# Shared expert of the MoE phase reworked to take 256 tokens per unit, with its up and down projections interleaved

A Trainium2 kernel in Tile, reviewed for correctness before it was run.

## The reference

~~~python
import numpy as np
import jax
import jax.numpy as jnp
def _softmax(x, axis=-1):
    return jax.nn.softmax(x, axis=axis)
def _gelu(x):
    return jax.nn.gelu(x, approximate=True)
def _silu(x):
    return jax.nn.silu(x)
def _sigmoid(x):
    return jax.nn.sigmoid(x)
def _layernorm(x, axis=-1, eps=1e-05):
    m = jnp.mean(x, axis=axis, keepdims=True)
    v = jnp.var(x, axis=axis, keepdims=True)
    return (x - m) / jnp.sqrt(v + eps)
def _scatter_add(tgt, idx, src, axis=0):
    return tgt.at[idx].add(src)
def _segment_sum(src, seg, n):
    return jax.ops.segment_sum(src, seg, n)
kernel_name = 'mk_seq_postln_d1_jaxref_r4_e660eb'
def setup_inputs(seed: int=0):
    np.random.seed(seed)
    _w = jnp.asarray
    def _L0_attn_setup():
        import jax, jax.numpy as jnp
        import numpy as np
        import math
        EPS = 1e-05
        K = 4
        N = 16
        def _causal_depthwise_conv(x, w, b):
            c = x.shape[-1]
            y = jax.lax.conv_general_dilated(x, w, window_strides=(1,), padding=[(K - 1, 0)], dimension_numbers=('NWC', 'WIO', 'NWC'), feature_group_count=c)
            return y + b
        key = jax.random.key(seed)
        b, l, d = (1, 512, 256)
        di = 2 * d
        dt_rank = math.ceil(d / 16)
        ks = jax.random.split(key, 8)
        s = 0.02
        return {'x': jax.random.normal(ks[0], (b, l, d), jnp.float32), 'norm_scale': jnp.ones((d,), jnp.float32), 'w_in': jax.random.normal(ks[1], (d, 4 * d), jnp.float32) * s, 'conv_w': jax.random.normal(ks[2], (K, 1, di), jnp.float32) * 0.2, 'conv_b': jnp.zeros((di,), jnp.float32), 'A_log': jax.random.normal(ks[3], (di, N), jnp.float32) * 0.5, 'D': jax.random.normal(ks[4], (di,), jnp.float32) * 0.1, 'w_xproj': jax.random.normal(ks[5], (di, dt_rank + 2 * N), jnp.float32) * s, 'w_dt': jax.random.normal(ks[6], (dt_rank, di), jnp.float32) * s, 'b_dt': jnp.zeros((di,), jnp.float32), 'w_out': jax.random.normal(ks[7], (di, d), jnp.float32) * s}
    _L0_attn_in = _L0_attn_setup()
    def _L0_ffn_setup():
        import jax, jax.numpy as jnp
        import numpy as np
        D, H, O, E, TOPK = (256, 1024, 256, 8, 2)
        B, S = (4, 256)
        key = jax.random.key(seed)
        ks = jax.random.split(key, 12)
        std = 0.02
        return {'hidden_states': jax.random.normal(ks[0], (B, S, D), dtype=jnp.float32), 'norm_weight': jnp.ones((D,), dtype=jnp.float32), 'router_w': jax.random.normal(ks[1], (E, D), dtype=jnp.float32) * std, 'sw1': jax.random.normal(ks[2], (D, H), dtype=jnp.float32) * (1.0 / np.sqrt(D)), 'sb1': jnp.zeros((H,), dtype=jnp.float32), 'sw2': jax.random.normal(ks[3], (H, O), dtype=jnp.float32) * (1.0 / np.sqrt(H)), 'sb2': jnp.zeros((O,), dtype=jnp.float32), 'ew1': jax.random.normal(ks[4], (E, D, H), dtype=jnp.float32) * (1.0 / np.sqrt(D)), 'eb1': jnp.zeros((E, H), dtype=jnp.float32), 'ew2': jax.random.normal(ks[5], (E, H, O), dtype=jnp.float32) * (1.0 / np.sqrt(H)), 'eb2': jnp.zeros((E, O), dtype=jnp.float32)}
    _L0_ffn_in = _L0_ffn_setup()
    _d = {'L0_attn_x': _L0_attn_in['x'], 'L0_attn_norm_scale': _L0_attn_in['norm_scale'], 'L0_attn_w_in': _L0_attn_in['w_in'], 'L0_attn_conv_w': _L0_attn_in['conv_w'], 'L0_attn_conv_b': _L0_attn_in['conv_b'], 'L0_attn_A_log': _L0_attn_in['A_log'], 'L0_attn_D': _L0_attn_in['D'], 'L0_attn_w_xproj': _L0_attn_in['w_xproj'], 'L0_attn_w_dt': _L0_attn_in['w_dt'], 'L0_attn_b_dt': _L0_attn_in['b_dt'], 'L0_attn_w_out': _L0_attn_in['w_out'], 'L0_ffn_norm_weight': _L0_ffn_in['norm_weight'], 'L0_ffn_router_w': _L0_ffn_in['router_w'], 'L0_ffn_sw1': _L0_ffn_in['sw1'], 'L0_ffn_sb1': _L0_ffn_in['sb1'], 'L0_ffn_sw2': _L0_ffn_in['sw2'], 'L0_ffn_sb2': _L0_ffn_in['sb2'], 'L0_ffn_ew1': _L0_ffn_in['ew1'], 'L0_ffn_eb1': _L0_ffn_in['eb1'], 'L0_ffn_ew2': _L0_ffn_in['ew2'], 'L0_ffn_eb2': _L0_ffn_in['eb2']}
    _x0 = _d['L0_attn_x']
    _d['L0_attn_x'] = jax.random.normal(jax.random.fold_in(jax.random.key(seed), 1), (4, 1024, 256), dtype=_x0.dtype)
    del _x0
    return _d
def reference(L0_attn_x, L0_attn_norm_scale, L0_attn_w_in, L0_attn_conv_w, L0_attn_conv_b, L0_attn_A_log, L0_attn_D, L0_attn_w_xproj, L0_attn_w_dt, L0_attn_b_dt, L0_attn_w_out, L0_ffn_norm_weight, L0_ffn_router_w, L0_ffn_sw1, L0_ffn_sb1, L0_ffn_sw2, L0_ffn_sb2, L0_ffn_ew1, L0_ffn_eb1, L0_ffn_ew2, L0_ffn_eb2):
    def _L0_attn_ref(x, norm_scale, w_in, conv_w, conv_b, A_log, D, w_xproj, w_dt, b_dt, w_out):
        import jax, jax.numpy as jnp
        import numpy as np
        import math
        EPS = 1e-05
        K = 4
        N = 16
        def _causal_depthwise_conv(x, w, b):
            c = x.shape[-1]
            y = jax.lax.conv_general_dilated(x, w, window_strides=(1,), padding=[(K - 1, 0)], dimension_numbers=('NWC', 'WIO', 'NWC'), feature_group_count=c)
            return y + b
        dt_rank = w_dt.shape[0]
        h = x * jax.lax.rsqrt(jnp.mean(x * x, axis=-1, keepdims=True) + EPS) * norm_scale
        h = h @ w_in
        xs, res = jnp.split(h, 2, axis=-1)
        res = jax.nn.silu(res)
        xs = jax.nn.silu(_causal_depthwise_conv(xs, conv_w, conv_b))
        proj = xs @ w_xproj
        delta, B, C = jnp.split(proj, [dt_rank, dt_rank + N], axis=-1)
        delta = jax.nn.softplus(delta @ w_dt + b_dt)
        A = -jnp.exp(A_log)
        deltaA = jnp.exp(delta[..., None] * A)
        deltaBx = (delta * xs)[..., None] * B[:, :, None, :]
        def combine(e_i, e_j):
            a_i, b_i = e_i
            a_j, b_j = e_j
            return (a_i * a_j, a_j * b_i + b_j)
        _, ys = jax.lax.associative_scan(combine, (deltaA, deltaBx), axis=1)
        y = jnp.einsum('blcn,bln->blc', ys, C)
        out = (y + xs * D) * res
        return x + out @ w_out
    def _L0_ffn_ref(hidden_states, norm_weight, router_w, sw1, sb1, sw2, sb2, ew1, eb1, ew2, eb2):
        import jax, jax.numpy as jnp
        import numpy as np
        D, H, O, E, TOPK = (256, 1024, 256, 8, 2)
        B, S = (4, 256)
        b, s, d = hidden_states.shape
        var = jnp.mean(jnp.square(hidden_states), axis=-1, keepdims=True)
        normed = hidden_states * jax.lax.rsqrt(var + 1e-08) * norm_weight
        shared = jnp.maximum(normed @ sw1 + sb1, 0.0) @ sw2 + sb2
        flat = normed.reshape(-1, d)
        T = flat.shape[0]
        probs = jax.nn.sigmoid(flat @ router_w.T)
        scores, idx = jax.lax.top_k(probs, TOPK)
        w = scores / (jnp.sum(scores, axis=-1, keepdims=True) + 1e-06)
        comb = jnp.zeros((T, E), dtype=flat.dtype)
        comb = comb.at[jnp.arange(T)[:, None], idx].add(w)
        h = jnp.maximum(jnp.einsum('td,edh->teh', flat, ew1) + eb1[None, :, :], 0.0)
        eo = jnp.einsum('teh,eho->teo', h, ew2) + eb2[None, :, :]
        routed = jnp.einsum('teo,te->to', eo, comb)
        return shared + routed.reshape(b, s, -1)
    x = L0_attn_x
    x = _layernorm(x + _L0_attn_ref(x, L0_attn_norm_scale, L0_attn_w_in, L0_attn_conv_w, L0_attn_conv_b, L0_attn_A_log, L0_attn_D, L0_attn_w_xproj, L0_attn_w_dt, L0_attn_b_dt, L0_attn_w_out), axis=-1)
    x = _layernorm(x + _L0_ffn_ref(x, L0_ffn_norm_weight, L0_ffn_router_w, L0_ffn_sw1, L0_ffn_sb1, L0_ffn_sw2, L0_ffn_sb2, L0_ffn_ew1, L0_ffn_eb1, L0_ffn_ew2, L0_ffn_eb2), axis=-1)
    return x
_drawn_inputs = setup_inputs
def setup_inputs(seed=0):
    import zlib
    import numpy as np
    out = dict(_drawn_inputs(seed))
    spreads = {'L0_attn_norm_scale': (1.0, 0.6),
     'L0_attn_conv_b': (0.0, 0.8),
     'L0_attn_b_dt': (0.0, 0.8),
     'L0_ffn_norm_weight': (1.0, 0.2),
     'L0_ffn_sb1': (0.0, 0.1),
     'L0_ffn_sb2': (0.0, 0.1),
     'L0_ffn_eb1': (0.0, 0.1),
     'L0_ffn_eb2': (0.0, 0.1)}
    factors = {'L0_attn_w_in': 8.0,
     'L0_attn_conv_w': 8.0,
     'L0_attn_A_log': 8.0,
     'L0_attn_D': 8.0,
     'L0_attn_w_xproj': 8.0,
     'L0_attn_w_dt': 8.0,
     'L0_attn_w_out': 8.0}
    for name, (base, spread) in spreads.items():
        noise = np.random.default_rng([zlib.crc32(name.encode()), seed]).standard_normal(out[name].shape)
        drawn = base * np.exp(spread * noise) if base else spread * noise
        out[name] = jnp.asarray(drawn.astype(out[name].dtype))
    for name, factor in factors.items():
        out[name] = (out[name] * factor).astype(out[name].dtype)
    return out
~~~

## The kernel before

This version passed the check below.

Parts that the change does not touch are left out, as marked.

~~~python
from contextlib import ExitStack
import concourse.bass as bass
import concourse.tile as tile
from concourse import mybir
from concourse.masks import make_identity
from concourse._compat import with_exitstack
F32 = mybir.dt.float32
AF = mybir.ActivationFunctionType
ALU = mybir.AluOpType
AX = mybir.AxisListType
P = 128
NSEQ, SEQ, D = 4, 1024, 256
DI = 2 * D
N = 16
R = 16
K = 4
H = 1024
E = 8
TOPK = 2
CHUNKS = [(512, 512)] * NSEQ
LEN, FIRST = {}, {}
for _b, _lens in enumerate(CHUNKS):
    for _c, _len in enumerate(_lens):
        LEN[_b, _c], FIRST[_b, _c] = _len, sum(_lens[:_c])
MAXC = max(LEN.values())
KD = D // P
KB = DI // P
HB = H // P
QUAD = 32
NPROJ = 4 * QUAD
CW, CB, CD, CDT, CA = 0, K, K + 1, K + 2, K + 3
NCHAN = K + 3 + N
SHARED = E
BS = P
TOKENS = NSEQ * SEQ
CAP = TOKENS
BLOCKS, _so_far = {}, 0
for (_b, _c), _len in LEN.items():
    _rows = (_b * SEQ + FIRST[_b, _c] + _len) * TOPK // BS
    _goal = _rows + E // 2 if _rows == TOKENS * TOPK // BS else max(_rows - (E - 3 if not _so_far else E // 2), 0)
    BLOCKS[_b, _c], _so_far = _goal - _so_far, _goal
_sure = 0
for (_b, _c), _len in list(LEN.items())[:-1]:
    _rows = (_b * SEQ + FIRST[_b, _c] + _len) * TOPK // BS
    _sure = min(_sure + BLOCKS[_b, _c], max(_rows - (E - 1), 0))
AT_END = TOKENS * TOPK // BS + E - 1 - _sure
NB = max(AT_END, *BLOCKS.values())
WEIGHT, TOKEN, W = D, D + 1, D + 2
STRIDE = CAP + BS
NS = BS + E * STRIDE
# ... lines 51 to 71 left out
):
    nc = tc.nc
    const = ctx.enter_context(tc.tile_pool(name="const", bufs=1))
    small = ctx.enter_context(tc.tile_pool(name="small", bufs=2))
    one = ctx.enter_context(tc.tile_pool(name="one", bufs=1))
    two = ctx.enter_context(tc.tile_pool(name="two", bufs=2))
    wide = ctx.enter_context(tc.tile_pool(name="wide", bufs=3))
    hid = ctx.enter_context(tc.tile_pool(name="hid", bufs=4))
    dram = ctx.enter_context(tc.tile_pool(name="dram", bufs=2, space=bass.MemoryType.DRAM))
    ps_mix = ctx.enter_context(tc.tile_pool(name="ps_mix", bufs=3, space=bass.MemoryType.PSUM))
    ps_da = ctx.enter_context(tc.tile_pool(name="ps_da", bufs=2, space=bass.MemoryType.PSUM))
    ps_up = ctx.enter_context(tc.tile_pool(name="ps_up", bufs=2, space=bass.MemoryType.PSUM))
    ps_dn = ctx.enter_context(tc.tile_pool(name="ps_dn", bufs=1, space=bass.MemoryType.PSUM))
    def load_x(b, c):
        first, n = FIRST[b, c], LEN[b, c]
        t = two.tile([P, n // P, D], F32, tag="x", name=f"x_{b}_{c}", bufs=3)
        nc.sync.dma_start(t, x[b, first : first + n, :].rearrange("(t p) d -> p t d", p=P))
        return t
    first_x = load_x(0, 0)
    norms_sb = const.tile([P, 2, KD], F32, tag="norms", name="norms_sb")
    nc.sync.dma_start(norms_sb, norms)
    w_in_sb = const.tile([P, KD, 2 * DI], F32, tag="w_in", name="w_in_sb")
    for half in (slice(0, DI), slice(DI, 2 * DI)):
        nc.sync.dma_start(w_in_sb[:, :, half], w_in[:, half].rearrange("(k p) m -> p k m", p=P))
    chan_sb = const.tile([P, KB, NCHAN], F32, tag="chan", name="chan_sb")
    nc.sync.dma_start(chan_sb, chan.rearrange("(k p) m -> p k m", p=P))
    w_xp_sb = const.tile([P, KB, NPROJ], F32, tag="w_xp", name="w_xp_sb")
# ... lines 99 to 102 left out
    w_dt_sb = const.tile([R, DI], F32, tag="w_dt", name="w_dt_sb")
    nc.sync.dma_start(w_dt_sb, w_dt)
    w_out_sb = const.tile([P, KB, D], F32, tag="w_out", name="w_out_sb")
    nc.sync.dma_start(w_out_sb, w_out.rearrange("(k p) m -> p k m", p=P))
    router_sb = const.tile([P, KD, E], F32, tag="router", name="router_sb")
    nc.sync.dma_start(router_sb, router.rearrange("(k p) e -> p k e", p=P))
    b2_sb = const.tile([E + 1, D], F32, tag="b2", name="b2_sb")
    nc.sync.dma_start(b2_sb, b2)
    ident = const.tile([P, P], F32, tag="ident", name="ident")
    make_identity(nc, ident)
    pick = const.tile([P, QUAD], BF16, tag="pick", name="pick")
    picked = one.tile([P, QUAD], F32, tag="o", name="picked")
# ... lines 115 to 118 left out
    before = const.tile([P, E, E], F32, tag="before", name="before")
# ... lines 120 to 129 left out
    upper = const.tile([P, P], F32, tag="upper", name="upper")
    ones = const.tile([P, P], F32, tag="ones", name="ones")
# ... lines 132 to 136 left out
    )
    count = max(NB, CAP // BS + 1)
    steps_i = one.tile([P, count], I32, tag="o", name="steps_i")
    nc.gpsimd.iota(steps_i, pattern=[[1, count]], base=0, channel_multiplier=0)
    steps = const.tile([P, count], F32, tag="steps", name="steps")
    nc.vector.tensor_copy(steps, steps_i)
    starts = const.tile([P, E], F32, tag="starts", name="starts")
    nc.vector.tensor_scalar(starts, steps[:, 0:E], float(STRIDE), float(BS), ALU.mult, ALU.add)
    full_at = const.tile([P, CAP // BS + 1], F32, tag="full_at", name="full_at")
    nc.vector.tensor_scalar(full_at, steps[:, 0 : CAP // BS + 1], float(BS), None, ALU.mult)
    a_sb = chan_sb[:, :, CA : CA + N]
    nc.scalar.activation(a_sb, a_sb, AF.Exp)
    nc.vector.tensor_scalar(a_sb, a_sb, -1.0, None, ALU.mult)
    state = const.tile([P, KB, N], F32, tag="state", name="state")
    eps = const.tile([P, 1], F32, tag="eps", name="eps")
    nc.vector.memset(eps, 1e-5)
    halos = const.tile([P, 2, KB, K - 1], F32, tag="halo", name="halos")
    rows_of = dram.tile([NS, W], F32, tag="rows", name="rows", bufs=1)
    sums_of = dram.tile([P + TOKENS, D], F32, tag="sums", name="sums", bufs=1)
    empty = const.tile([P, W], F32, tag="empty", name="empty")
# ... lines 157 to 160 left out
    def fill():
        nc.sync.dma_start(rows_of[0:BS, :], empty)
        nc.sync.dma_start(sums_of[0:P, :], empty[:, 0:D])
    def rsqrt(v, name, engine=nc.gpsimd):
        shape = list(v.shape)
        y = small.tile(shape, F32, tag="root", name=f"root_{name}")
# ... lines 167 to 169 left out
        t = small.tile(shape, F32, tag="nt", name=f"nt_{name}")
# ... lines 171 to 176 left out
    def stats(src, mv, tiles, name):
        for t in range(tiles.start, tiles.stop):
            st = small.tile([P, 6], F32, tag="bnst", name=f"bnst_{name}_{t}")
            nc.vector.bn_stats(st, src[:, t, :])
            nc.vector.bn_aggr(mv[:, t, :], st)
    def to_channels(hn, which, dst, name):
        for k in range(KD):
            pt = ps_mix.tile([P, hn.shape[1] * P], F32, tag="mix", name=f"pt_{name}_{k}")
# ... lines 185 to 192 left out
    def scaled(src, scale, mean, dst, name):
        tiles = src.shape[1]
        shift = small.tile([P, tiles], F32, tag="shift", name=f"shift_{name}")
# ... lines 196 to 210 left out
    def front(b, c):
        s = f"{b}_{c}"
        TC, TT = LEN[b, c], LEN[b, c] // P
        x_sb = xs_in[b, c]
        alone = (b, c) == chunks[0]
        hn = two.tile([P, TT, D], F32, tag="rowset", name=f"hn1_{s}")
        ms = small.tile([P, TT], F32, tag="ms", name=f"ms_{s}")
# ... lines 218 to 232 left out
        hT = two.tile([P, KD, TC], F32, tag="hT", name=f"hT_{s}")
        yield from to_channels(hn, 0, hT, f"n1_{s}")
        yield
        def projected(m):
            pi = ps_mix.tile([P, TC], F32, tag="mix", name=f"pi_{s}_{m}")
# ... lines 238 to 243 left out
        def gate():
            res = one.tile([P, KB, TC], F32, tag="res", name=f"res_{s}")
# ... lines 246 to 253 left out
        xs = two.tile([P, KB, TC], F32, tag="xs", name=f"xs_{s}")
# ... lines 255 to 271 left out
        if c > 0:
            halo = halos[:, (c - 1) % 2]
            come = one.tile([P, KB, K - 1], F32, tag="come", name=f"come_{s}")
            part = one.tile([P, KB, K - 1], F32, tag="come1", name=f"come1_{s}")
# ... lines 276 to 295 left out
        pp = ps_mix.tile([NPROJ, TC], F32, tag="mix", name=f"pp_{s}")
# ... lines 297 to 300 left out
        parts = two.tile([NPROJ, TC], BF16, tag="parts", name=f"parts_{s}")
        yield
        low_rank = one.tile([2 * QUAD if alone else R, TC], F32, tag="proj", name=f"proj_{s}")
# ... lines 304 to 308 left out
        left = ps_mix.tile([NPROJ, TC], F32, tag="mix", name=f"left_{s}")
# ... lines 310 to 315 left out
        delta = two.tile([P, KB, TC], F32, tag="delta", name=f"delta_{s}")
        y = two.tile([P, KB, TC], F32, tag="y", name=f"y_{s}")
        for k in range(KB):
            pz = ps_mix.tile([P, TC], F32, tag="mix", name=f"pz_{s}_{k}")
# ... lines 320 to 325 left out
            e = two.tile([P, TC], F32, tag="e", name=f"e_{s}_{k}")
# ... lines 327 to 337 left out
            u = ps_mix.tile([P, TC], F32, tag="mix", name=f"u_{s}_{k}")
# ... lines 339 to 356 left out
    def over_partitions(step, row):
        b, c, n = step
        TC = LEN[b, c]
        pb = ps_mix.tile([P, TC], F32, tag="mix", name=f"pb_{b}_{c}_{row}")
# ... lines 361 to 365 left out
    def inputs(step, pb):
# ... lines 367 to 369 left out
        copy = two.tile([P, TC], F32, tag="b", name=f"b_{b}_{c}_{n}")
        nc.scalar.copy(copy, pb)
        hs = wide.tile([P, KB, TC], F32, tag="s", name=f"hs_{b}_{c}_{n}")
        nc.vector.tensor_tensor(
# ... lines 374 to 376 left out
        for k in range(on_pool, KB):
            nc.gpsimd.tensor_tensor(hs[:, k, :], xs[:, k, :], copy, ALU.mult)
        return hs
    by_token, scaled_inputs = [], []
    def turned():
        xs, TT = scans[chunks[0]][0], LEN[chunks[0]] // P
        low_rank = by_token.pop()
        pt = ps_up.tile([P, TT, 2 * QUAD], F32, tag="up", name="low_rank_T")
        for t in range(TT):
            nc.tensor.transpose(
                pt[:, t, :], low_rank[:, t * P : (t + 1) * P], ident[0 : 2 * QUAD, 0 : 2 * QUAD]
            )
        B_T = const.tile([P, TT, N], F32, tag="B_T", name="B_T_sb")
        nc.scalar.copy(B_T, pt[:, :, QUAD : QUAD + N])
        x_T = two.tile([P, TT, DI], F32, tag="w2", name="x_T")
        by_token.extend((x_T, B_T))
        for k in range(KB):
            pt = ps_up.tile([P, TT, P], F32, tag="up", name=f"x_T_{k}")
            for t in range(TT):
                nc.tensor.transpose(pt[:, t, :], xs[:, k, t * P : (t + 1) * P], ident)
            nc.scalar.copy(x_T[:, :, k * P : (k + 1) * P], pt)
            if k % 2:
                yield
    def diagonal(step):
        n, TT = step[2], LEN[chunks[0]] // P
        d = two.tile([P, TT, P], F32, tag="w1", name=f"diagonal_{n}")
        shape = [P, TT, P]
# ... lines 404 to 406 left out
        )
        return d
    def products(step, d):
        n, TT = step[2], LEN[chunks[0]] // P
        for k in range(KB):
            pool, tag = (ps_dn, "dn") if (n * KB + k) % 3 == 2 else (ps_up, "up")
            pu = pool.tile([P, TT, P], F32, tag=tag, name=f"in_{n}_{k}")
            for t in range(TT):
                nc.tensor.matmul(
                    pu[:, t, :], lhsT=by_token[0][:, t, k * P : (k + 1) * P], rhs=d[:, t, :],
                    start=True, stop=True,
                )
            scaled_inputs.append(pu.rearrange("p t j -> p (t j)"))
            yield
    def by_pe(step):
        return step[0:2] == chunks[0] and step[2] >= 3
    def scan(step, hs, of):
        b, c, n = step
        delta, TC = scans[b, c][1], LEN[b, c]
        for k in of:
            if by_pe(step):
                da = hid.tile([P, TC], F32, tag="h", name=f"da_{b}_{c}_{n}_{k}")
            else:
                da = ps_da.tile([P, TC], F32, tag="da", name=f"da_{b}_{c}_{n}_{k}")
# ... lines 431 to 433 left out
            nc.vector.tensor_tensor_scan(
                hs[:, k, :], da, scaled_inputs.pop(0) if by_pe(step) else hs[:, k, :], 0.0 if c == 0 else state[:, k, n : n + 1],
                ALU.mult, ALU.add,
            )
    def keep(step, hs):
        b, c, n = step
        if c + 1 < len(CHUNKS[b]):
            nc.scalar.copy(state[:, :, n : n + 1], hs[:, :, LEN[b, c] - 1 : LEN[b, c]])
    def outputs(step, hs, pb):
        b, c, n = step
        y = scans[b, c][2]
        nc.vector.tensor_tensor(hs, hs, pb.unsqueeze(1).to_broadcast([P, KB, LEN[b, c]]), ALU.mult)
        nc.gpsimd.tensor_tensor(y, y, hs, ALU.add)
    def turns(of):
        def wait(halves, quarters):
            for _ in range(quarters if of in chunks[-2:] else halves):
                yield
        return wait
    def tail(b, c):
        s = f"{b}_{c}"
        TC, TT = LEN[b, c], LEN[b, c] // P
        at = P + b * SEQ + FIRST[b, c]
        own_sums = sums_of[at : at + TC, :]
        wait = turns((b, c))
        x_sb, res, y = xs_in.pop((b, c)), gates.pop((b, c)), scans.pop((b, c))[2]
        if (b, c) == chunks[-1]:
            for k in range(KB):
                nc.vector.tensor_tensor(y[:, k, :], y[:, k, :], res[:, k, :], ALU.mult)
        else:
            nc.gpsimd.tensor_tensor(y, y, res, ALU.mult)
            yield from wait(3, 6)
        summed = two.tile([P, TT, D], F32, tag="rowset", name=f"summed_{s}")
        mv = small.tile([P, TT, 2], F32, tag="mv", name=f"mv_{s}")
        for half in range(2):
            po = ps_mix.tile([P, TT // 2, D], F32, tag="mix", name=f"po_{s}_{half}")
            for i in range(TT // 2):
                t = half * TT // 2 + i
                for k in range(KB):
                    ins = nc.tensor.matmul(
                        po[:, i, :], lhsT=y[:, k, t * P : (t + 1) * P], rhs=w_out_sb[:, k, :],
                        start=(k == 0), stop=(k == KB - 1),
                    )
                    if i == k == 0:
                        tc.keep_in_program_order(ins)
            yield from wait(1, 2)
            two_of = slice(half * TT // 2, (half + 1) * TT // 2)
            nc.vector.scalar_tensor_tensor(
                summed[:, two_of, :], x_sb[:, two_of, :], 2.0, po, ALU.mult, ALU.add
            )
            stats(summed, mv, two_of, s)
            yield from wait(1, 0)
        var = small.tile([P, 2, TT], F32, tag="var", name=f"var_{s}")
        nc.gpsimd.tensor_scalar(var[:, 0, :], mv[:, :, 1], 1.0, 1e-5, ALU.mult, ALU.add)
        nc.gpsimd.tensor_scalar(var[:, 1, :], var[:, 0, :], 1e-8, 0.0, ALU.mult, ALU.add)
        nc.gpsimd.tensor_tensor(var[:, 1, :], var[:, 1, :], mv[:, :, 1], ALU.add)
        rstd = rsqrt(var, f"l1_{s}")
        yield from wait(3, 6)
        hn = one.tile([P, TT, W], F32, tag="hn2", name=f"hn2_{s}")
        nc.gpsimd.iota(
            hn[:, :, TOKEN : TOKEN + 1].bitcast(I32), pattern=[[P, TT], [1, 1]],
            base=at, channel_multiplier=1,
        )
        scaled(summed, rstd[:, 1, :], mv[:, :, 0], hn, f"n2_{s}")
        yield from wait(2, 1)
        while shared_left:
            yield
        shared_left.extend(range(TC // BS))
        x1T = one.tile([P, KD, TC], F32, tag="x1T", name=f"x1T_{s}")
        for _ in to_channels(hn, 1, x1T, f"n2_{s}"):
            yield from wait(1, 2)
        pr = ps_mix.tile([P, MAXC], F32, tag="mix", name=f"pr_{s}")
        few = [P, TT, E]
        ends_at = [0]
        def part(*shape):
            n = 1
            for d in shape:
                n *= d
            t = pr[:, ends_at[0] : ends_at[0] + n]
            ends_at[0] += n
            return t if len(shape) == 1 else t.rearrange("p (a b) -> p a b", a=shape[0])
        logits, probs2, taken, rank = (part(TT, E) for _ in range(4))
        den, flat = part(TT), part(max(TT * E, planned(b, c)) * E)
        for t in range(TT):
            for k in range(KD):
                nc.tensor.matmul(
                    logits[:, t, :],
                    lhsT=x1T[:, k, t * P : (t + 1) * P],
                    rhs=router_sb[:, k, :],
                    start=(k == 0), stop=(k == KD - 1),
                )
        scaled(summed, rstd[:, 0, :], mv[:, :, 0], summed, f"l1_{s}")
        nc.scalar.dma_start(own_sums.rearrange("(t p) d -> p t d", p=P), summed)
        yield
        probs = small.tile(few, F32, tag="probs", name=f"probs_{s}")
# ... lines 528 to 532 left out
        ahead = one.tile(full, F32, tag="ahead", name=f"ahead_{s}")
# ... lines 534 to 540 left out
        both = one.tile(few, F32, tag="both", name=f"both_{s}")
        nc.vector.tensor_scalar(both, rank, float(TOPK), None, ALU.is_lt)
        nc.vector.tensor_reduce(den, taken, AX.X, ALU.add)
        rden = small.tile([P, TT], F32, tag="rden", name=f"rden_{s}")
        nc.vector.tensor_scalar(rden, den, 1e-6, None, ALU.add)
        nc.vector.reciprocal(rden, rden)
        comb = one.tile([P, TT, E + 1], F32, tag="comb", name=f"comb_{s}")
# ... lines 548 to 551 left out
        mine = one.tile([P, TOPK, TT, E], F32, tag="mine", name=f"mine_w_{s}")
# ... lines 553 to 556 left out
        weights = one.tile([P, TOPK, TT], F32, tag="weights", name=f"weights_{s}")
        nc.vector.tensor_reduce(weights, mine, AX.X, ALU.add)
        sofar = two.tile([P, TT + 1, E], F32, tag="sofar", name=f"sofar_{s}")
        if sofar_of:
            nc.gpsimd.tensor_copy(sofar[:, 0, :], sofar_of[-1])
        else:
            nc.gpsimd.memset(sofar[:, 0, :], 0.0)
        sofar_of.append(sofar[:, TT, :])
        for t in range(TT):
            nc.gpsimd.tensor_tensor(sofar[:, t + 1, :], sofar[:, t, :], both[:, t, :], ALU.add)
        yield from wait(1, 3)
        pc = ps_mix.tile([E + 1, TC], F32, tag="mix", name=f"pc_{s}")
        for t in range(TT):
            nc.tensor.transpose(pc[:, t * P : (t + 1) * P], comb[:, t, :], ident)
        combT = one.tile([E + 1, TC], F32, tag="combT", name=f"combT_{s}")
        nc.scalar.copy(combT, pc)
        channels[b, c] = (x1T, combT)
        yield from by_expert(b, c, hn, rank, weights, both, sofar, part, flat)
    def by_expert(b, c, hn, rank, weights, both, sofar, part, flat):
        s = f"{b}_{c}"
        wait = turns((b, c))
        TT, blocks, last_chunk = LEN[b, c] // P, planned(b, c), (b, c) == chunks[-1]
        few = [P, TT, E]
        place = part(TT + 1, E)
        nc.tensor.matmul(place, lhsT=ones, rhs=sofar, start=True, stop=False)
        nc.tensor.matmul(place[:, 0:TT, :], lhsT=upper, rhs=both, start=False, stop=True)
        yield from wait(1, 2)
        counts = place[:, TT, :]
        row = one.tile(few, F32, tag="row", name=f"row_{s}")
# ... lines 586 to 588 left out
        mine = one.tile([P, TOPK, TT, E], F32, tag="mine", name=f"mine_{s}")
# ... lines 590 to 593 left out
        to = two.tile([P, TOPK, TT], I32, tag="to", name=f"to_{s}")
# ... lines 595 to 597 left out
        def scatter(i):
            nc.gpsimd.tensor_copy(hn[:, :, WEIGHT : WEIGHT + 1], weights[:, i, :].unsqueeze(2))
            for t in range(TT):
                ins = nc.gpsimd.indirect_dma_start(
                    rows_of[:, :],
                    bass.IndirectOffsetOnAxis(to[:, i, t : t + 1].bitcast(U32), 0),
                    hn[:, t, :], None,
                ).ins
                for other in scatters:
                    tc.declare_no_dep(ins, other, reason="no two choices share a row")
                for other in taken_from:
                    tc.declare_no_dep(ins, other, reason="rows behind those of full blocks")
                scatters.append(ins)
        if last_chunk:
            gaps = one.tile([P, E], I32, tag="gaps", name="gaps")
            nc.vector.tensor_tensor(gaps, counts, starts, ALU.add)
            for e in range(E):
                where = nc.sync.value_load(gaps[0:1, e : e + 1], min_val=BS, max_val=NS - BS)
                ins = nc.sync.dma_start(rows_of[bass.ds(where, BS), :], empty).ins
                for other in taken_from + scatters:
                    tc.declare_no_dep(ins, other, reason="rows behind those of any token")
                scatters.append(ins)
        if not blocks:
            scatter(0)
            yield
            scatter(1)
            routes[b, c] = (scatters, None)
            return
        if not done_of:
            done_of.append(one.tile([P, E], F32, tag="done", name="done"))
            nc.gpsimd.memset(done_of[0], 0.0)
        done = done_of[0]
        levels = [P, E, CAP // BS]
        over = one.tile(levels, F32, tag="ahead", name=f"over_{s}")
        level = full_at[:, 0 : CAP // BS] if last_chunk else full_at[:, 1:]
        nc.vector.tensor_tensor(
            over, counts.unsqueeze(2).to_broadcast(levels),
            level.unsqueeze(1).to_broadcast(levels), ALU.is_gt if last_chunk else ALU.is_ge,
        )
        there = one.tile([P, E], F32, tag="there", name=f"there_{s}")
# ... lines 638 to 641 left out
        ee = one.tile([P, E, E], F32, tag="ee", name=f"ee_{s}")
        nc.vector.tensor_tensor(ee, before, left.unsqueeze(1).to_broadcast([P, E, E]), ALU.mult)
        scatter(0)
        yield from wait(1, 2)
        scatter(1)
        base, ends, first, whose, first_of = part(E), part(E), part(E), part(blocks), part(blocks)
        is_one = place.rearrange("p a b -> p (a b)")[:, 0:blocks]
        there_is = one.tile([P, blocks], F32, tag="there_is", name=f"there_is_{s}")
# ... lines 650 to 652 left out
        past = one.tile(be, F32, tag="ahead", name=f"past_{s}")
# ... lines 654 to 662 left out
        )
        nc.vector.tensor_tensor(first, done, base, ALU.subtract)
        firsts = one.tile([P, E], F32, tag="firsts", name=f"firsts_{s}")
        nc.vector.scalar_tensor_tensor(firsts, first, float(BS), starts, ALU.mult, ALU.add)
        nc.vector.tensor_tensor(of, of, firsts.unsqueeze(1).to_broadcast(be), ALU.mult)
        nc.vector.tensor_reduce(first_of, of, AX.X, ALU.add)
        nc.vector.tensor_scalar(is_one, whose, float(E), float(BS), ALU.is_lt, ALU.mult)
        nc.vector.tensor_tensor(there_is, step, is_one, ALU.mult)
        plan = two.tile([P, 2, blocks], I32, tag="plan", name=f"plan_{s}")
        nc.vector.tensor_scalar(plan[:, 0, :], whose, float(E - 1), None, ALU.min)
        nc.vector.tensor_tensor(plan[:, 1, :], first_of, there_is, ALU.add)
        if not last_chunk:
            nc.vector.tensor_scalar(first, base, -1.0, float(blocks), ALU.mult, ALU.add)
            worked = one.tile([P, E], F32, tag="firsts", name=f"worked_{s}")
            nc.vector.scalar_tensor_tensor(worked, first, 0.0, there, ALU.max, ALU.min)
            nc.gpsimd.tensor_tensor(done, done, worked, ALU.add)
        else:
            over = one.tile([P, 1], I32, tag="over", name="blocks_over")
            nc.vector.tensor_scalar(
                over, ends[:, E - 1 :], float(-BLOCKS[b, c]), 0.0, ALU.add, ALU.max
            )
            blocks_over.append(over)
        routes[b, c] = (scatters, plan)
    units = []
    for b, c in chunks:
        units += [(b, c, SHARED, j) for j in range(LEN[b, c] // BS)]
        units += [(b, c, None, j) for j in range(BLOCKS[b, c])]
    half = HB // 2
    last = len(units)
    at_end = [(*chunks[-1], None, j) for j in range(BLOCKS[chunks[-1]], AT_END)]
    def ready(u):
        b, c, e, j = units[u]
        return (b, c) in (routes if e is None else channels)
    def key(u):
        b, c, e, j = units[u]
        return b, c, e if e is not None else -1 - j
    held = {}
    def need(u, layer):
        if u >= last:
            return None
        b, c, e, j = units[u]
        if e is None and not ready(u):
            return None
        w = held.setdefault(key(u), {})
        if layer not in w:
            if e is None and not w:
                plan = routes[b, c][1]
                who = nc.sync.value_load(plan[0:1, 0, j : j + 1], min_val=0, max_val=E - 1)
                w["of"] = bass.ds(who, 1)
            shared, routed, k, m = (sw1, ew1, KD, H) if layer == "w1" else (sw2, ew2, HB, D)
            w[layer] = two.tile([P, k, m], F32, tag=layer, name=f"{layer}_{u}")
            if e is None:
                src = routed[w["of"]].rearrange("e (k p) m -> p (e k) m", p=P)
                bias = b1[:, w["of"], :].rearrange("p e k -> p (e k)")
            else:
                src = shared.rearrange("(k p) m -> p k m", p=P)
                bias = b1[:, SHARED, :]
            if layer == "w1":
                w["b"] = small.tile([P, HB], F32, tag="wb", name=f"wb_{u}", bufs=3)
                nc.sync.dma_start(w["b"], bias)
            nc.sync.dma_start(w[layer], src)
        return w[layer]
    blocks_in, rows_in = {}, {}
    evictions = []
    def load_rows(u):
        if u >= last or units[u][2] is not None or u in blocks_in or not ready(u):
            return
        b, c, e, j = units[u]
        scatters, plan = routes[b, c]
        first = nc.sync.value_load(plan[0:1, 1, j : j + 1], min_val=0, max_val=NS - BS)
        xb = two.tile([P, W], F32, tag="xb", name=f"xb_{u}", bufs=5)
        ins = nc.sync.dma_start(xb, rows_of[bass.ds(first, BS), :]).ins
        for scatter in scatters:
            tc.add_manual_dep(
                ins, scatter.name,
                mybir.DependencyInfo(mybir.DependencyClass.Sync, mybir.DependencyReason.DATA),
                reason="rows of any scatter",
            )
        taken_from.append(ins)
        blocks_in[u] = xb
    def rows_T(u):
        if u >= last or u in rows_in or not ready(u):
            return
        b, c, e, j = units[u]
        if e is not None:
            rows_in[u] = channels[b, c][0][:, :, j * BS : (j + 1) * BS]
            return
        load_rows(u)
        xb = blocks_in[u]
        xT = two.tile([P, KD, BS], F32, tag="xT", name=f"xT_{u}")
        pt = ps_up.tile([P, KD, BS], F32, tag="up", name=f"pbt_{u}")
        for k in range(KD):
            nc.tensor.transpose(pt[:, k, :], xb[:, k * P : (k + 1) * P], ident)
        def evict():
            for k in range(KD):
                nc.scalar.activation(
                    xT[:, k, :], pt[:, k, :], AF.Identity, scale=norms_sb[:, 1, k : k + 1]
                )
        evictions.append(evict)
        rows_in[u] = xT
    def up(u, hidden):
        rows_T(u)
        evict_all()
        w, xT = need(u, "w1"), rows_in.pop(u)
        wb = held[key(u)]["b"]
        for h in range(2):
            pu = ps_up.tile([P, half, BS], F32, tag="up", name=f"pu_{u}_{h}")
            for i in range(half):
                for k in range(KD):
                    at = (h * half + i) * P
                    nc.tensor.matmul(
                        pu[:, i, :], lhsT=w[:, k, at : at + P], rhs=xT[:, k, :],
                        start=(k == 0), stop=(k == KD - 1),
                    )
            def evict(h=h, pu=pu):
                t = hid.tile([P, half, BS], F32, tag="h", name=f"h_{u}_{h}")
                for i in range(half):
                    m = h * half + i
                    nc.scalar.activation(t[:, i, :], pu[:, i, :], AF.Relu, bias=wb[:, m : m + 1])
                hidden.append(t)
            evictions.append(evict)
            yield
            evict_all()
    def evict_all():
        while evictions:
            evictions.pop(0)()
    shared_rows, pending = {}, []
    def down(u, hidden):
        b, c, e, j = units[u]
        w = need(u, "w2")
        pd = ps_dn.tile([P, D], F32, tag="dn", name=f"pd_{u}")
        for h in range(2):
            for i in range(half):
                m = h * half + i
                nc.tensor.matmul(
                    pd, lhsT=hidden[h][:, i, :], rhs=w[:, m, :],
                    start=(m == 0), stop=(m == HB - 1 and e is None),
                )
            yield
            evict_all()
        if e is not None:
            nc.tensor.matmul(
                pd, lhsT=channels[b, c][1][:, j * BS : (j + 1) * BS], rhs=b2_sb,
                start=False, stop=True,
            )
            shared_left.pop()
            if j % 2 == 0:
                shared_rows[b, c] = one.tile([P, 2, D], F32, tag="rs", name=f"rs_{u}")
            rs = shared_rows[b, c]
            nc.scalar.copy(rs[:, j % 2, :], pd)
            if j % 2:
                first = P + b * SEQ + FIRST[b, c] + (j - 1) * BS
                def add():
                    nc.gpsimd.dma_start(
                        sums_of[first : first + 2 * BS, :].rearrange("(t p) d -> p t d", p=P),
                        rs, accum_op=ALU.add,
                    )
                pending.append(add)
            return
        xb = blocks_in.pop(u)
        rb = two.tile([P, D], F32, tag="rb", name=f"rb_{u}", bufs=3)
        nc.scalar.activation(rb, pd, AF.Copy, scale=xb[:, WEIGHT : WEIGHT + 1])
        def add():
            nc.gpsimd.indirect_dma_start(
                sums_of[:, :],
                bass.IndirectOffsetOnAxis(xb[:, TOKEN : TOKEN + 1].bitcast(U32), 0),
                rb, None, compute_op=ALU.add,
            )
        pending.append(add)
    def moe():
        hidden = {}
        for u in range(last):
            if u not in hidden:
                while not ready(u):
                    while pending:
                        pending.pop(0)()
                    yield False
                hidden[u] = []
                for _ in up(u, hidden[u]):
                    yield True
            for v in range(u + 1, u + 3):
                need(v, "w1")
            if u + 1 < last and ready(u + 1):
                hidden[u + 1] = []
                for _ in up(u + 1, hidden[u + 1]):
                    yield True
            evict_all()
            need(u + 3, "w1")
            for v in range(u, u + 2):
                need(v, "w2")
            rows_T(u + 2)
            while pending:
                pending.pop(0)()
            for _ in down(u, hidden.pop(u)):
                yield True
            need(u + 2, "w2")
            load_rows(u + 3)
            load_rows(u + 4)
        while pending:
            pending.pop(0)()
    def finish():
        tags = ["xs", "delta", "y"]
        pieces, at = [], 0
        for i, tiles in enumerate((4, 8, 8, 8, 4)):
            o = two.tile([P, tiles, D], F32, tag=tags[i % 3], name=f"o_{i}")
            rows = slice(at * P, (at + tiles) * P)
            nc.sync.dma_start(
                o, sums_of[P + rows.start : P + rows.stop, :].rearrange("(t p) d -> p t d", p=P)
            )
            dst = out.rearrange("b s d -> (b s) d")[rows, :].rearrange("(t p) d -> p t d", p=P)
            pieces.append((o, dst))
            at += tiles
        def scale(o, dst, rstd, shift):
            tiles = o.shape[1]
            on_act = (5 * tiles + 4) // 8
            for t in range(tiles):
                if t < on_act:
                    nc.scalar.activation(
                        o[:, t, :], o[:, t, :], AF.Identity,
                        bias=shift[:, t : t + 1], scale=rstd[:, t : t + 1],
                    )
                else:
# ... lines 885 to 891 left out
            nc.sync.dma_start(dst[:, on_act:, :], o[:, on_act:, :])
        ahead = None
        for i, (o, dst) in enumerate(pieces):
            tiles = o.shape[1]
            mv = small.tile([P, tiles, 2], F32, tag="mv2", name=f"mv2_{i}")
            stats(o, mv, slice(0, tiles), f"l2_{i}")
            var = small.tile([P, tiles], F32, tag="var2", name=f"var2_{i}")
            nc.vector.tensor_scalar(var, mv[:, :, 1], 1e-5, None, ALU.add)
            newton = nc.gpsimd if i + 1 < len(pieces) else nc.vector
            rstd = rsqrt(var, f"l2_{i}", newton)
            shift = small.tile([P, tiles], F32, tag="shift", name=f"shift_l2_{i}")
            newton.tensor_tensor(shift, mv[:, :, 0], rstd, ALU.mult)
            newton.tensor_scalar(shift, shift, -1.0, 0.0, ALU.mult, ALU.add)
            if ahead is not None:
                scale(*ahead)
            ahead = o, dst, rstd, shift
# ... lines 908 to 911 left out
    def advance(count):
        for _ in range(count):
            if not next(work, False):
                return False
        return True
    def side(of):
        for g in list(of):
# ... lines 919 to 929 left out
    fill()
    hs, late = inputs(order[0], over_partitions(order[0], 0)), None
    beside.append(turned())
    coming = iter(())
    for i, step in enumerate(order):
# ... lines 935 to 937 left out
        for k in range(KB):
            if k == 0 and more and n + 1 < N:
                if by_pe(order[i + 1]):
                    over_b = diagonal(order[i + 1])
                else:
                    over_b = over_partitions(order[i + 1], n + 1)
            if k == KB // 2 and more and by_pe(order[i + 1]):
                coming = products(order[i + 1], over_b)
            next(coming, None)
            if k == KB // 2:
                over_c = over_partitions(step, N + n)
                if more and n + 1 == N:
                    over_b = over_partitions(order[i + 1], 0)
            scan(step, hs, [k])
            if k == 0 and late is not None:
                keep(*late[0:2])
            if k == KB // 2 - 1:
# ... lines 955 to 966 left out
            if k == KB - 1:
                late = (step, hs, over_c)
                if more and by_pe(order[i + 1]):
                    hs = wide.tile([P, KB, LEN[b, c]], F32, tag="s", name=f"hs_{b}_{c}_{n + 1}")
# ... lines 971 to 996 left out
def kernel(**inputs):
# ... lines 998 to 1032 left out
    args = [
        nc.dram_tensor(k, v.shape, mybir.dt.from_np(v.dtype), kind="ExternalInput").ap()
        for k, v in arrays.items()
    ]
    out = nc.dram_tensor("out", (NSEQ, SEQ, D), F32, kind="ExternalOutput").ap()
# ... lines 1038 to 1042 left out
~~~

## The change

The shared expert now handles two 128-token blocks as one unit, so each up-projection weight load streams 256 columns instead of 128 and the number of matmul instructions and weight loads falls. The hidden layer is produced in four quarters of two 128-row slices. Two quarters are made in `up`; the other two are made inside `down_shared` between down-projection steps, so that the four `h` buffers still suffice. Both token blocks accumulate side by side in one PSUM tile `pd` of `[P, 2, D]`, which is then evicted by a single copy and added to `sums_of` by one accumulating DMA.

~~~diff
--- before.py
+++ after.py
@@ -31,8 +31,9 @@
 CW, CB, CD, CDT, CA = 0, K, K + 1, K + 2, K + 3
 NCHAN = K + 3 + N
 SHARED = E
 BS = P
+PAIR = 2 * BS
 TOKENS = NSEQ * SEQ
 CAP = TOKENS
 BLOCKS, _so_far = {}, 0
 for (_b, _c), _len in LEN.items():
@@ -496,9 +497,9 @@
         scaled(summed, rstd[:, 1, :], mv[:, :, 0], hn, f"n2_{s}")
         yield from wait(2, 1)
         while shared_left:
             yield
-        shared_left.extend(range(TC // BS))
+        shared_left.extend(range(TC // PAIR))
         x1T = one.tile([P, KD, TC], F32, tag="x1T", name=f"x1T_{s}")
         for _ in to_channels(hn, 1, x1T, f"n2_{s}"):
             yield from wait(1, 2)
         pr = ps_mix.tile([P, MAXC], F32, tag="mix", name=f"pr_{s}")
@@ -684,9 +685,9 @@
             blocks_over.append(over)
         routes[b, c] = (scatters, plan)
     units = []
     for b, c in chunks:
-        units += [(b, c, SHARED, j) for j in range(LEN[b, c] // BS)]
+        units += [(b, c, SHARED, j) for j in range(LEN[b, c] // PAIR)]
         units += [(b, c, None, j) for j in range(BLOCKS[b, c])]
     half = HB // 2
     last = len(units)
     at_end = [(*chunks[-1], None, j) for j in range(BLOCKS[chunks[-1]], AT_END)]
@@ -744,9 +745,9 @@
         if u >= last or u in rows_in or not ready(u):
             return
         b, c, e, j = units[u]
         if e is not None:
-            rows_in[u] = channels[b, c][0][:, :, j * BS : (j + 1) * BS]
+            rows_in[u] = channels[b, c][0][:, :, j * PAIR : (j + 1) * PAIR]
             return
         load_rows(u)
         xb = blocks_in[u]
         xT = two.tile([P, KD, BS], F32, tag="xT", name=f"xT_{u}")
@@ -759,13 +760,37 @@
                     xT[:, k, :], pt[:, k, :], AF.Identity, scale=norms_sb[:, 1, k : k + 1]
                 )
         evictions.append(evict)
         rows_in[u] = xT
+    def quarter(u, q, xT, hidden):
+        w, wb = held[key(u)]["w1"], held[key(u)]["b"]
+        pu = ps_up.tile([P, 2, PAIR], F32, tag="up", name=f"pu_{u}_{q}")
+        for i in range(2):
+            for k in range(KD):
+                at = (2 * q + i) * P
+                nc.tensor.matmul(
+                    pu[:, i, :], lhsT=w[:, k, at : at + P], rhs=xT[:, k, :],
+                    start=(k == 0), stop=(k == KD - 1),
+                )
+        def evict():
+            t = hid.tile([P, 2, PAIR], F32, tag="h", name=f"h_{u}_{q}")
+            for i in range(2):
+                m = 2 * q + i
+                nc.scalar.activation(t[:, i, :], pu[:, i, :], AF.Relu, bias=wb[:, m : m + 1])
+            hidden.append(t)
+        evictions.append(evict)
     def up(u, hidden):
         rows_T(u)
         evict_all()
         w, xT = need(u, "w1"), rows_in.pop(u)
         wb = held[key(u)]["b"]
+        if units[u][2] is not None:
+            for q in range(2):
+                quarter(u, q, xT, hidden)
+                yield
+                evict_all()
+            hidden.append(xT)
+            return
         for h in range(2):
             pu = ps_up.tile([P, half, BS], F32, tag="up", name=f"pu_{u}_{h}")
             for i in range(half):
                 for k in range(KD):
@@ -785,41 +810,60 @@
             evict_all()
     def evict_all():
         while evictions:
             evictions.pop(0)()
-    shared_rows, pending = {}, []
+    pending = []
+    def down_shared(u, hidden, w):
+        b, c, e, j = units[u]
+        xT = hidden.pop()
+        pd = ps_dn.tile([P, 2, D], F32, tag="dn", name=f"pd_{u}")
+        for q in range(4):
+            for i in range(2):
+                m = 2 * q + i
+                for t in range(2):
+                    nc.tensor.matmul(
+                        pd[:, t, :], lhsT=hidden[q][:, i, t * P : (t + 1) * P], rhs=w[:, m, :],
+                        start=(m == 0), stop=False,
+                    )
+            if q == 3:
+                for t in range(2):
+                    at = j * PAIR + t * P
+                    nc.tensor.matmul(
+                        pd[:, t, :], lhsT=channels[b, c][1][:, at : at + P], rhs=b2_sb,
+                        start=False, stop=True,
+                    )
+            yield
+            evict_all()
+            if q < 2:
+                quarter(u, q + 2, xT, hidden)
+                yield
+                evict_all()
+        shared_left.pop()
+        rs = one.tile([P, 2, D], F32, tag="rs", name=f"rs_{u}")
+        nc.scalar.copy(rs, pd)
+        first = P + b * SEQ + FIRST[b, c] + j * PAIR
+        def add():
+            nc.gpsimd.dma_start(
+                sums_of[first : first + PAIR, :].rearrange("(t p) d -> p t d", p=P),
+                rs, accum_op=ALU.add,
+            )
+        pending.append(add)
     def down(u, hidden):
         b, c, e, j = units[u]
         w = need(u, "w2")
+        if e is not None:
+            yield from down_shared(u, hidden, w)
+            return
         pd = ps_dn.tile([P, D], F32, tag="dn", name=f"pd_{u}")
         for h in range(2):
             for i in range(half):
                 m = h * half + i
                 nc.tensor.matmul(
                     pd, lhsT=hidden[h][:, i, :], rhs=w[:, m, :],
-                    start=(m == 0), stop=(m == HB - 1 and e is None),
+                    start=(m == 0), stop=(m == HB - 1),
                 )
             yield
             evict_all()
-        if e is not None:
-            nc.tensor.matmul(
-                pd, lhsT=channels[b, c][1][:, j * BS : (j + 1) * BS], rhs=b2_sb,
-                start=False, stop=True,
-            )
-            shared_left.pop()
-            if j % 2 == 0:
-                shared_rows[b, c] = one.tile([P, 2, D], F32, tag="rs", name=f"rs_{u}")
-            rs = shared_rows[b, c]
-            nc.scalar.copy(rs[:, j % 2, :], pd)
-            if j % 2:
-                first = P + b * SEQ + FIRST[b, c] + (j - 1) * BS
-                def add():
-                    nc.gpsimd.dma_start(
-                        sums_of[first : first + 2 * BS, :].rearrange("(t p) d -> p t d", p=P),
-                        rs, accum_op=ALU.add,
-                    )
-                pending.append(add)
-            return
         xb = blocks_in.pop(u)
         rb = two.tile([P, D], F32, tag="rb", name=f"rb_{u}", bufs=3)
         nc.scalar.activation(rb, pd, AF.Copy, scale=xb[:, WEIGHT : WEIGHT + 1])
         def add():
~~~

## The check

The check is the build for the chip, then a run in the instruction-level simulator with its race detector on. The run must end, and the outputs must be finite and agree with the reference within bounds. The ways it can end:

A. it passes
B. a data race: two accesses to the same memory (SBUF, PSUM or DRAM) that nothing orders, a PSUM bank conflict among them
C. a semaphore race: a wait that different increments can meet, or an increment or clear that is not ordered with a wait and can change what the wait sees
D. deadlock or hang: instructions wait on each other for ever, whether the build finds the cycle, the simulator stops, or the run times out
E. NaN or inf turns up in an output or on the way
F. wrong values: finite, but they differ from the reference by more than the check allows
G. a read of memory that was never written or still holds another tile's data, or an access out of bounds
H. the build refuses the kernel: no space, an operand or instruction that the hardware rules do not allow, or a check of the builder such as low-precision accumulation
I. the chip stops the program with an error

## The review, before the run

**PSUM accumulation in `down_shared` (least trusted).** `pd = ps_dn.tile([P, 2, D], F32, ...)` holds 2 × 256 × 4 = 2048 bytes per partition, exactly one bank. Two accumulation groups, `pd[:, 0, :]` and `pd[:, 1, :]`, share that bank and all four quadrants. The `t` loop is innermost, so the groups are open together, and each begins with `start=(m == 0)`.

The Trainium skill's page "PSUM — Partial Sum Buffer" says a starting matmul clears the written-bits of the whole 2 KiB bank over the quadrants it writes. It leaves the data alone. A later matmul without the flag adds where the bit is set and overwrites where it is clear.

Traced in order:
- m=0, t=0, start: bits cleared, columns 0–255 written, their bits set.
- m=0, t=1, start: the whole bank's bits are cleared, those of columns 0–255 included. Columns 256–511 are written and their bits set.
- m=1, t=0, no start: the bits of columns 0–255 are clear, so this product overwrites the m=0 product.
- m=1, t=1, no start: bits set, so it adds correctly.
- m=2..7 and the bias matmul add correctly for both.

The first 128 tokens of every pair therefore lose the m=0 term, one eighth of the hidden width. With `sw1` at 1/16 and `sw2` at 1/32, the shared output has a spread near 0.7. The missing term's spread is about sqrt(128 × 0.5)/32 = 0.25. Against a residual of order one before the last layernorm, that is an error of tenths on half of all tokens. It is finite, nothing is unwritten, and PE order is respected, so no race or NaN precedes it.

Older code does not do this. `po`, `logits` and the routed `pu` finish one group before starting the next, and `place` uses a single start over its full width. The new `quarter` also keeps `k` inside `i`, so it is safe.

**Hidden buffers.** `hid` has four slots, and `[P, 2, PAIR]` equals the old 512 floats. The order of first writes is S0q0, S0q1, S1q0, S1q1, S0q2, S0q3. S0q2 needs S0q0's slot, which is free after the q=0 matmuls; S0q3 follows S0q1 in the same way. With a routed unit ahead, R0h0 and R0h1 take S0q2's and S0q3's slots. No cycle.

**List order.** `hidden.append(xT)` follows both evictions, and `hidden.pop()` takes it back first. `hidden[2]` and `hidden[3]` are appended by `evict_all()` before q=2 and q=3 read them.

**Weights held longer.** Shared `w1` and `wb` are now read until the last quarter inside `down(S1)`. `need(u + 3, "w1")` at S0 may request R1's tile, a third for two slots, so it waits for the last shared quarter. Those quarters depend only on shared weights, `x1T` and R0's already placed tile. The wait costs overlap but closes no cycle. `wb` with three slots behaves likewise for R2.

**Release of `x1T` and `combT`.** `shared_left.extend(range(TC // PAIR))` gives 2, and two units pop once each after their last read. The next chunk's `while shared_left` guard still covers the later `x1T` reads.

**Yield count.** A pair gives 2 in `up` plus 6 in `down_shared`, which is 8. Two old blocks also gave 8, so pacing is unchanged.

**Shapes and indices.** `rhs=xT[:, k, :]` has 256 columns, and two such outputs fill one bank. `at = j * PAIR + t * P` and `first` cover 512 tokens in two units. `rs` and its DMA keep the old shape.

**PSUM slots.** `pd` takes the only `dn` slot; quarters use `up` and are evicted before the next is made. `rows_T(u + 2)` leaves one pending tile, evicted before quarter 2.

**Remaining doubt.** The result depends on the simulator clearing bits per bank rather than per written column. A check on open groups could also stop the run earlier.

Chances: A 8%, B 1%, C 1%, D 4%, E 1%, F 80%, G 2%, H 2%, I 1%.

Forecast: F.

## The result

The version deadlocked.

~~~text
DeadlockException: Deadlock detected!
Tile comb_1_0_4048 (needed by I-4049, InstMemset from kernel.py::549) is waiting for a slot of tag 'comb' of pool 'one' (bufs=1); all of that tag's slots are held by comb_0_1_2535.
Tile hn2_1_0_3818 (needed by I-3819, InstIota from kernel.py::493) is waiting for a slot of tag 'hn2' of pool 'one' (bufs=1); all of that tag's slots are held by hn2_0_1_2393.
Tile w1_2_1809 (needed by I-1812, InstDMACopy from kernel.py::724) is waiting for a slot of tag 'w1' of pool 'two' (bufs=2); all of that tag's slots are held by w1_0_1515, w1_3_1660.
Tile x_2_1_4085 (needed by I-4086, InstDMACopy from kernel.py::89) is waiting for a slot of tag 'x' of pool 'two' (bufs=3); all of that tag's slots are held by x_1_0_721, x_1_1_1499, x_2_0_2568.
Tile x1T_0_1_2437 (needed by I-2463, InstActivation from kernel.py::191) is waiting for a slot of tag 'x1T' of pool 'one' (bufs=1); all of that tag's slots are held by x1T_0_0_1368.
Tile da_1_0_9_2_2709 (needed by I-2710, InstActivation from kernel.py::432) is waiting for a slot of tag 'da' of pool 'ps_da' (bufs=2); all of that tag's slots are held by da_1_0_9_0_2643, da_1_0_9_1_2655.
If the tiles on a line above must be live at the same time, raise bufs= for their tag or give some of them another tag.
  line 1082, in kernel: with tile.TileContext(nc) as tc:
~~~

## The repair

A later version passed the same check. Against the failing version:

~~~diff
--- before.py
+++ after.py
@@ -806,59 +806,64 @@
                     nc.scalar.activation(t[:, i, :], pu[:, i, :], AF.Relu, bias=wb[:, m : m + 1])
                 hidden.append(t)
             evictions.append(evict)
             yield
             evict_all()
     def evict_all():
         while evictions:
             evictions.pop(0)()
     pending = []
-    def down_shared(u, hidden, w):
+    def down_shared(u, hidden, ahead):
         b, c, e, j = units[u]
-        xT = hidden.pop()
+        w, xT = need(u, "w2"), hidden.pop()
         pd = ps_dn.tile([P, 2, D], F32, tag="dn", name=f"pd_{u}")
         for q in range(4):
+            if q >= 2:
+                next(ahead, None)
+                yield
+                evict_all()
             for i in range(2):
                 m = 2 * q + i
                 for t in range(2):
                     nc.tensor.matmul(
                         pd[:, t, :], lhsT=hidden[q][:, i, t * P : (t + 1) * P], rhs=w[:, m, :],
-                        start=(m == 0), stop=False,
+                        start=(m == t == 0), stop=False,
                     )
             if q == 3:
                 for t in range(2):
                     at = j * PAIR + t * P
                     nc.tensor.matmul(
                         pd[:, t, :], lhsT=channels[b, c][1][:, at : at + P], rhs=b2_sb,
-                        start=False, stop=True,
+                        start=False, stop=(t == 1),
                     )
             yield
             evict_all()
             if q < 2:
                 quarter(u, q + 2, xT, hidden)
                 yield
                 evict_all()
+            if q == 1:
+                need(u + 2, "w1")
+        for _ in ahead:
+            pass
         shared_left.pop()
         rs = one.tile([P, 2, D], F32, tag="rs", name=f"rs_{u}")
         nc.scalar.copy(rs, pd)
         first = P + b * SEQ + FIRST[b, c] + j * PAIR
         def add():
             nc.gpsimd.dma_start(
                 sums_of[first : first + PAIR, :].rearrange("(t p) d -> p t d", p=P),
                 rs, accum_op=ALU.add,
             )
         pending.append(add)
     def down(u, hidden):
         b, c, e, j = units[u]
         w = need(u, "w2")
-        if e is not None:
-            yield from down_shared(u, hidden, w)
-            return
         pd = ps_dn.tile([P, D], F32, tag="dn", name=f"pd_{u}")
         for h in range(2):
             for i in range(half):
                 m = h * half + i
                 nc.tensor.matmul(
                     pd, lhsT=hidden[h][:, i, :], rhs=w[:, m, :],
                     start=(m == 0), stop=(m == HB - 1),
                 )
             yield
@@ -878,32 +883,38 @@
         for u in range(last):
             if u not in hidden:
                 while not ready(u):
                     while pending:
                         pending.pop(0)()
                     yield False
                 hidden[u] = []
                 for _ in up(u, hidden[u]):
                     yield True
-            for v in range(u + 1, u + 3):
-                need(v, "w1")
+            routed = units[u][2] is None
+            need(u + 1, "w1")
+            if routed:
+                need(u + 2, "w1")
+            ahead = iter(())
             if u + 1 < last and ready(u + 1):
                 hidden[u + 1] = []
-                for _ in up(u + 1, hidden[u + 1]):
+                ahead = up(u + 1, hidden[u + 1])
+            if routed:
+                for _ in ahead:
                     yield True
-            evict_all()
-            need(u + 3, "w1")
+                evict_all()
+                need(u + 3, "w1")
             for v in range(u, u + 2):
                 need(v, "w2")
             rows_T(u + 2)
             while pending:
                 pending.pop(0)()
-            for _ in down(u, hidden.pop(u)):
+            of = hidden.pop(u)
+            for _ in down(u, of) if routed else down_shared(u, of, ahead):
                 yield True
             need(u + 2, "w2")
             load_rows(u + 3)
             load_rows(u + 4)
         while pending:
             pending.pop(0)()
     def finish():
         tags = ["xs", "delta", "y"]
         pieces, at = [], 0
~~~

## Which parts matter

Each of these was run through the same check:

- only the part of the repair at lines 825 to 825 (from `start=(m == 0), stop=False,`) of the failing version: deadlocked, as before
- only the part of the repair at lines 832 to 832 (from `start=False, stop=True,`) of the failing version: deadlocked, as before
- only the part of the repair at lines 853 to 855 (from `if e is not None:`) of the failing version: was refused by the build ("AssertionError: matmul output partition dimension mismatch: expected 256 (lhsT free dimension), but got 128 /   line 967, in other_work: owed = owed - 1.0 if advance(1) else 0.0 /   line 955, in advance: if not next(work, False):")
- the repair without its part at lines 840 to 840 (from `shared_left.pop()`) of the failing version: was refused by the build ("IndexError: list index out of range /   line 977, in other_work: owed = owed - 1.0 if advance(1) else 0.0 /   line 965, in advance: if not next(work, False):")
- the repair without its part at lines 853 to 855 (from `if e is not None:`) of the failing version: passed the check
- the repair without its part at lines 887 to 900 (from `for v in range(u + 1, u + 3):`) of the failing version: was refused by the build ("AssertionError: matmul output partition dimension mismatch: expected 256 (lhsT free dimension), but got 128 /   line 975, in other_work: owed = owed - 1.0 if advance(1) else 0.0 /   line 963, in advance: if not next(work, False):")

## Why

The deadlock is over the two slots of tag `w1`, and the decisive line is "Tile w1_2_1809 ... all of that tag's slots are held by w1_0_1515, w1_3_1660."

**Which units these are.** With `PAIR`, chunk (0,0) has two shared units, 0 and 1. `BLOCKS` for it is 8 - 5 = 3, so units 2, 3 and 4 are routed. Units 0 and 1 share one `key`, so `w1_0` serves both.

**How w1_3 came before w1_2.** `need` returns None for a routed unit while `routes` lacks its chunk. `channels[b, c]` is set before `by_expert` begins, and `routes[b, c]` only at its end, with yields between. In trip u=0, `for v in range(u + 1, u + 3)` reached v=2 too early and got None. `up(1)` then yielded. After it, `need(u + 3, "w1")` found the route ready and made `w1_3`. No other call can ask for the `w1` of unit 3 before trip u=1 asks for that of unit 2, and the tile numbers 1660 and 1809 agree.

**The cycle, in code order.**
1. `w1_0` and `w1_3` are written in trip u=0. `w1_3` is first read by `up(3)`, well after all that follows.
2. Trip u=1 calls `need(2, "w1")`. The load of `w1_2` waits for `w1_0`.
3. `up(2)` writes `pu_2_0` of tag `up` from `w1_2`.
4. `down_shared(1)` issues `quarter(u, q + 2, xT, hidden)`, the last readers of `w1_0`. Their `up` and `h` tiles come after those of `up(2)`.

Tiles of one tag are first written in code order, so the quarters of step 4 stand behind `pu_2_0`. That waits for `w1_2`, which waits for `w1_0`, which those quarters must release.

In the version before, every read of shared `w1` was inside `up`, ahead of the next unit's `up`. An early `w1_5` would have been harmless there.

The same quarters read `x1T_0_0`, so the `x1T_0_1` line follows from the stall. The `hn2`, `comb`, `x` and `da` lines fit as consequences, but the text left out keeps that from being traced.

**What the repair does.** For a shared unit, `moe` no longer runs `up(u + 1)` before the down projection. It hands the generator over as `ahead`. `down_shared` first issues quarters 2 and 3, and only at `q >= 2` calls `next(ahead, None)`. The last reads of `w1_0` now precede `pu_2_0` in code. A shared unit also no longer calls `need(u + 3, "w1")`; it asks for `u + 2` after its own last quarter is issued. Even if `w1_3` still came first, no reader of `w1_0` would stand behind a matmul that reads `w1_2`. This is a cure, not a silencing.

**What the runs settle.** The changes to `start` and `stop`, each alone, left the deadlock as before, so neither by itself cures it. Dropping `if e is not None:` from `down` is tidying: the repair that kept those lines passed. Alone, that removal sends shared units through `down` and is refused for 256 against 128; the repair without the `moe` part fails the same way. Without the part that drains `ahead`, the build ends in an IndexError, since `up` is not driven as far as `hidden.append(xT)`. No run separates the late `up(u + 1)` from the changed `need` calls. A smaller repair, moving only `up(u + 1)` behind the quarters, is not run.

**A second defect.** `start=(m == 0)` for both `t` starts two open groups in one bank. By the Trainium skill's page "PSUM — Partial Sum Buffer" the second start makes the first half lose its m=0 term. The repair's `start=(m == t == 0)` removes that. No run with the old flags got past the build, so its effect is not run.

## On a chip

As it stands nothing reaches a chip, because the build raises the exception while giving out slots. If the tensor instructions were issued in this code order with the same waits, the engine would hang: matmuls that need `w1_2` would stand before those that release its slot. That is inferred from the code, and the skill's page "Debugging Trainium Hangs" names unsatisfiable dependencies as a cause of hangs.

## The review in hindsight

The review looked at the right tag and closed it too soon: "Those quarters depend only on shared weights, `x1T` and R0's already placed tile. The wait costs overlap but closes no cycle." It assumed that `w1_2` is placed in trip u=0. The printed lines `if e is None and not ready(u):` and `return None` in `need` show that it need not be. `channels[b, c]` is set before `by_expert`, and `routes[b, c]` after its yields, so a route can become ready between `need(2, "w1")` and `need(3, "w1")`.

With that case open, asking who reads `w1_0` last would have ended it: `quarter` in `down_shared(1)`, which stands after `up(2)`. The review took R0's tiles as coming before the second shared unit's later quarters, but never crossed that order with a `w1_2` still waiting for its slot.

The tracing of the PSUM flags agrees with the skill page and with the repaired line `start=(m == t == 0)`. The build stopped before any value was computed, so that defect, likely real, was not the first failure and the forecast F missed.

## What to carry to other kernels

When a change moves a tile's last read later in the code, list every tile of the same tag whose first write now precedes that read, and what else is queued between the two. Do this for each order in which conditional prefetches can succeed: one that returns early when its data is not ready lets a later tile take the slot first. Finding one defect does not tell which fails first, since a slot deadlock stops the build before wrong values can appear.
